# A change to a kernel

A Trainium2 kernel in raw Bass. Each change is traced through the code before it is run; then its result is given, and at the end why.

## The inputs

From the reference program:

~~~python
kernel_name = 'mk_prb_d1_jaxref_r4_a31bfd'
_drawn_inputs = setup_inputs
def setup_inputs(seed: int=0):
    np.random.seed(seed)
    _w = jnp.asarray
    def _L0_attn_setup():
        import jax, jax.numpy as jnp
        import numpy as np
        import math
        B, L, D_MODEL = (2, 512, 256)
        NUM_HEADS = 16
        FEATURE_DIM = 16
        HEAD_DIM = D_MODEL // NUM_HEADS
        EPS = 1e-12
        def taylor_exp(x):
            d = x.shape[-1]
            r2 = math.sqrt(2.0)
            rd = math.sqrt(d)
            rrd = math.sqrt(rd)
            x2 = (x[..., :, None] * x[..., None, :]).reshape(*x.shape[:-1], d * d) / r2
            ones = jnp.ones_like(x[..., :1])
            return jnp.concatenate([ones, x / rrd, x2 / rd], axis=-1)
        key = jax.random.key(seed)
        k0, k1, k2, k3, k4 = jax.random.split(key, 5)
        hidden_states = jax.random.normal(k0, (B, L, D_MODEL), dtype=jnp.float32)
        s = 1.0 / math.sqrt(D_MODEL)
        Wq = jax.random.normal(k1, (FEATURE_DIM * NUM_HEADS, D_MODEL), dtype=jnp.float32) * s
        Wk = jax.random.normal(k2, (FEATURE_DIM * NUM_HEADS, D_MODEL), dtype=jnp.float32) * s
        Wv = jax.random.normal(k3, (NUM_HEADS * HEAD_DIM, D_MODEL), dtype=jnp.float32) * s
        Wo = jax.random.normal(k4, (D_MODEL, NUM_HEADS * HEAD_DIM), dtype=jnp.float32) * s
        return {'hidden_states': hidden_states, 'Wq': Wq, 'Wk': Wk, 'Wv': Wv, 'Wo': Wo}
    _L0_attn_in = _L0_attn_setup()
    def _L0_ffn_setup():
        import jax, jax.numpy as jnp
        import numpy as np
        E = 8
        TOP_K = 2
        DIM = 256
        HID = 512
        key = jax.random.key(seed)
        k1, k2, k3, k4, k5 = jax.random.split(key, 5)
        s = 0.02
        x = jax.random.normal(k1, (2, 512, DIM), dtype=jnp.float32)
        Wg = jax.random.normal(k2, (DIM, E), dtype=jnp.float32) * s
        W1 = jax.random.normal(k3, (E, DIM, HID), dtype=jnp.float32) * s
        W2 = jax.random.normal(k4, (E, DIM, HID), dtype=jnp.float32) * s
        W3 = jax.random.normal(k5, (E, HID, DIM), dtype=jnp.float32) * s
        return {'x': x, 'Wg': Wg, 'W1': W1, 'W2': W2, 'W3': W3}
    _L0_ffn_in = _L0_ffn_setup()
    _d = {'L0_attn_hidden_states': _L0_attn_in['hidden_states'], 'L0_attn_Wq': _L0_attn_in['Wq'], 'L0_attn_Wk': _L0_attn_in['Wk'], 'L0_attn_Wv': _L0_attn_in['Wv'], 'L0_attn_Wo': _L0_attn_in['Wo'], 'L0_ffn_Wg': _L0_ffn_in['Wg'], 'L0_ffn_W1': _L0_ffn_in['W1'], 'L0_ffn_W2': _L0_ffn_in['W2'], 'L0_ffn_W3': _L0_ffn_in['W3']}
    _x0 = _d['L0_attn_hidden_states']
    _d['L0_attn_hidden_states'] = jax.random.normal(jax.random.fold_in(jax.random.key(seed), 1), (8, 512, 256), dtype=_x0.dtype)
    del _x0
    return _d
def setup_inputs(seed=0):
    import zlib
    import numpy as np
    out = dict(_drawn_inputs(seed))
    spreads = {}
    factors = {'L0_ffn_Wg': 3.884, 'L0_ffn_W1': 3.387, 'L0_ffn_W2': 3.356, 'L0_ffn_W3': 3.354}
    for name, (base, spread) in spreads.items():
        noise = np.random.default_rng([zlib.crc32(name.encode()), seed]).standard_normal(out[name].shape)
        drawn = base * np.exp(spread * noise) if base else spread * noise
        out[name] = jnp.asarray(drawn.astype(out[name].dtype))
    for name, factor in factors.items():
        out[name] = (out[name] * factor).astype(out[name].dtype)
    return out
~~~

## The kernel

This version passes the check below. Parts that the changes do not touch are left out, as marked.

~~~python
from contextlib import ExitStack
import concourse.bass as bass
from concourse import mybir
P = 128
NTOK = 4096
D = 256
NB = NTOK // P
NBATCH = 8
NE = 8
HID = 512
H = 16
NT = 2 * NB + NE - 1
NEG = -3.0e38
HA = 17
GR = 4
XW = D + NE + 8
VW = D + NE
PAIRS = 2 * NTOK // NBATCH
SPARE = 2 * NTOK
# ... lines 20 to 28 stand in the diff
I32 = mybir.dt.int32
U32 = mybir.dt.uint32
ALU = mybir.AluOpType
ACT = mybir.ActivationFunctionType
AX = mybir.AxisListType
# ... lines 34 to 36 left out
def slot_b(n):
    b, qd = divmod(n, 4)
    steps = [("T", b, 0)] if qd == 0 else []
    if n:
        steps.append(("t", (n - 1) // 4, (n - 1) % 4))
    if qd == 0:
        steps.append(("c", b, 2))
    elif qd == 1:
        steps += [("x", b + 1, 0), ("x", b + 1, 1)] if b < LAST else []
    elif qd == 2:
        steps += [("c", b + 1, 0)] if b < LAST else []
    else:
        steps.append(("y", b, 0))
        steps += [("c", b + 1, 1)] if b < LAST else []
    return steps
def slot_c(n):
    b, qd = divmod(n, 4)
    if qd == 0:
        return ([("y", b - 1, 1)] if b else []) + [("c", b, 3), ("r", b, 0)]
    if qd == 1:
        return ([("o", b - 1, 0)] if b else []) + ([("v", b + 1, 0), ("v", b + 1, 1)] if b < LAST else [])
    if qd == 2:
        return ([("v", b + 1, 2), ("v", b + 1, 3)] if b < LAST else []) + ([("o", b - 1, 1)] if b else [])
    return [("C", b + 1, 0)] if b < LAST else [("G", 0, 0)]
# ... lines 61 to 67 stand in the diff
    steps = list(FIRST)
    for n in range(NQ):
        steps += slot_a(n) + slot_b(n) + slot_c(n)
# ... lines 71 to 76 left out
def build(nc, x, wqk, wv, wo, w12, w3, out):
    with ExitStack() as ctx:
# ... lines 79 to 87 left out
            def take(self, name, words, dt=F32, shape=None):
                lo, self.at = self.at, self.at + -(-words // 8) * 8
                assert self.at <= self.hi, (name, self.at, self.hi)
                n = words * 2 if dt == BF16 else words
                t = nc.alloc_sbuf_tensor_at(name, [P, n], dt, offset=org + 4 * lo)[:, :]
                if shape is None:
                    return t
                dims = "abcdef"[:len(shape)]
                return t.rearrange(f"p ({' '.join(dims)}) -> p {' '.join(dims)}", **dict(zip(dims, shape)))
        keep = Region(0, 344)
        ident = keep.take("ident", P)
        glist = keep.take("glist", 72, I32)
        texp = keep.take("texp", 72, I32)
        km = keep.take("km", 2)
        pidx = keep.take("pidx", 2, I32)
        pf = keep.take("pf", 2)
        warm = keep.take("warm", 1)
        A0 = room - 49152
        B0, D0, E0 = A0 + 8192, A0 + 16384, A0 + 32768
        W3h = Region(A0, B0).take("w3h", 8192, F32R, (NE * 4, D))
        W3l = Region(B0, D0).take("w3l", 8192, F32R, (NE * 4, D))
        W3r = Region(B0, D0).take("w3r", 8192, F32, (NE * 4, D))
        W12h = Region(D0, E0).take("w12h", 16384, F32R, (NE * 4, HID))
        W12l = Region(E0, room).take("w12l", 16384, F32R, (NE * 4, HID))
        W12r = Region(E0, room).take("w12r", 16384, F32, (NE * 4, HID))
        banks = ctx.enter_context(nc.psum_tensor("banks", [P, 8, 512], F32))
# ... lines 114 to 121 left out
        rq = Region(344, A0)
        Ks = rq.take("Ks", 2048, F32, (2, 2, 512))
        below = rq.take("below", 128, F32, (4, 32))
        Cs = rq.take("Cs", 128, F32, (4, 32))
        CT = rq.take("CT", 16, F32, (4, 4))
# ... lines 127 to 132 stand in the diff
        cb = rq.take("cb", NE)
        off = rq.take("off", NE)
        sel = rq.take("sel", 64, F32, (NBATCH, NE))
        cumt = rq.take("cumt", NE)
        gapt = rq.take("gapt", NE)
        rown = rq.take("rown", P)
        lists = rq.take("lists", P)
# ... lines 140 to 153 left out
        rw = w3_lo(6, 8)
# ... lines 155 to 159 left out
        gt8 = rr.take("gt8", 64, F32, (NE, NE))
        step8 = rr.take("step8", 64, F32, (NBATCH, NE))
        iota = rr.take("iota", P)
        i128 = rr.take("i128", 32)
        ge8 = rr.take("ge8", 64, F32, (NE, NE))
# ... lines 165 to 168 left out
        i8m = rr.take("i8m", NE)
        tl = rr.take("tl", NE)
        end = rr.take("end", NE)
        of = rr.take("of", 4)
        ones = rw.take("ones", P)
# ... lines 174 to 180 stand in the diff
        wqk_r = rs.take("wqk_r", 1024, F32, (2, 512))
        wv_r = rs.take("wv_r", 2 * VW, F32, (2, VW))
        wo_r = rs.take("wo_r", 512, F32, (2, D))
        xa = [w12_lo(n).take(f"xa{i}", 1024, F32, (4, D)) for i, n in enumerate((8, 10, 13, 15))]
        r8 = Region(D0 + 8192, D0 + 11264)
        xb = [r8.take(f"xb{i}", 4 * XW, F32, (4, XW)) for i in range(2)]
        Wvh = r8.take("Wvh", 2 * VW, F32R, (2, VW))
        zero = r8.take("zero", XW)
        sm = r8.take("sm", 32, F32, (2, 4, 4))
        q9 = w12_lo(9)
        Wvl = q9.take("Wvl", 2 * VW, F32R, (2, VW))
        iota_i = q9.take("iota_i", P, I32)
        ids_i = q9.take("ids_i", 32, I32)
        st6 = q9.take("st6", 48, F32, (2, 4, 6))
        mv = q9.take("mv", 16, F32, (2, 4, 2))
        xTh = w12_hi(11).take("xTh", 1024, F32R, (2, 512))
        xTl = w12_lo(11).take("xTl", 1024, F32R, (2, 512))
        Wqh = w12_hi(12).take("Wqh", 1024, F32R, (2, 512))
# ... lines 199 to 203 left out
        Woh = r15.take("Woh", 512, F32R, (2, D))
        Wol = r15.take("Wol", 512, F32R, (2, D))
        i8 = iota[:, 0:NE]
        xs_d = nc.dram_tensor("xs_scr", (SPARE + P, XW), F32, kind="Internal").ap()
        xin = x.rearrange("(b i p) c -> b p i c", i=4, p=P)
        ores = out[0:NTOK, :].rearrange("(b i p) c -> b p i c", i=4, p=P)
        signals("c_ones", "c_id", "c_z", "c_cs0", "c_below", "c_one", "c_onesb", "c_trib", "c_iota", "c_ids", "c_p",
# ... lines 211 to 220 stand in the diff
            m, n = MISC[key]
            e.wait_ge(s[f"m{m}"], n)
# ... lines 223 to 226 left out
        def bb(ap, n=NB):
            return ap.unsqueeze(2).to_broadcast([P, n, NE])
        def be(ap, n=NB):
            return ap.unsqueeze(1).to_broadcast([P, n, NE])
        def unit(n):
            return slice(2 * n, 2 * n + 2)
        def rows(n):
            return slice(4 * n, 4 * n + 4)
        def x_landed(e, b):
            e.wait_ge(s[f"d_x{b % 4}"], 16 * (b // 4 + (b % 4 != 0)))
# ... lines 237 to 247 stand in the diff
                done(e, "o", b, h)
                e.dma_start(ores[b][:, 2 * h:2 * h + 2, :], xa[b % 4][:, 2 * h:2 * h + 2, :]).then_inc(s[f"d_o{b % 4}"], 16)
            def load_w12(n):
                e.dma_start(W12r[:, unit(n), :], w12[:, unit(n), :]).then_inc(s[f"d_w{n}"], 16)
            def load_w3(n):
                e.dma_start(W3r[:, rows(n), :], w3[:, rows(n), :]).then_inc(s[f"d_t{n}"], 16)
            for b in range(NBATCH):
                if b == 0:
                    e.wait_ge(s["v_wa"], 3)
                if b < 4:
                    load_w12(2 * b)
                if b == LAST:
                    e.wait_ge(s["p_qk"], 4 * NBATCH)
# ... lines 261 to 263 left out
                if b == LAST - 1:
                    e.wait_ge(s["p_v"], 4 * NBATCH)
# ... lines 266 to 291 left out
            e.wait_ge(s["p_t"], NQ)
# ... lines 293 to 295 left out
            e.wait_ge(s["v_te"], 1)
            load_w3(6)
            e.wait_ge(s["p_o"], 2 * NBATCH)
# ... lines 299 to 303 left out
        def gpsimd_program(e):
            e.memset(ones[:], 1.0).then_inc(s["c_ones"], 1)
            e.wait_ge(s["c_ones"], 1)
# ... lines 307 to 312 stand in the diff
            e.memset(below[:], 0.0).then_inc(s["c_below"], 1)
# ... lines 314 to 345 stand in the diff
                    e.wait_ge(s["p_gt"], t - GR + 1)
                e.indirect_dma_start(xg[:, t % GR, :], None, xs_d,
                                     bass.IndirectOffsetOnAxis(glist[:, t:t + 1].bitcast(U32), 0)).then_inc(s[f"d_g{t % GR}"], 16)
            def scatter(t):
# ... lines 350 to 353 left out
                    e.wait_ge(s["d_z"], 32)
                else:
# ... lines 356 to 365 stand in the diff
            e.wait_ge(s["d_xs1"], 512)
            e.wait_ge(s["d_z"], 32)
# ... lines 368 to 383 stand in the diff
                    if n >= 2 and h == 0:
                        e.wait_ge(s["p_av"], n - 1)
                    e.activation(T0[n % 2][:, 2 * h:2 * h + 2, :], banks[:, 2 * h:2 * h + 2, :], ACT.Square, scale=0.25,
# ... lines 387 to 394 left out
            def squares2(n):
                e.wait_ge(s["p_s"], 5 * n + 5)
                e.activation(T2[:], banks[:, 0:4, 0:256], ACT.Square, scale=0.25, bias=1.0).then_inc(s["a_s"], 1)
            def step(kind, b, k):
                if kind == "x":
                    e.wait_ge(s["p_x"], 2 * b + k + 1)
                    if b:
                        e.wait_ge(s["p_qk"], 4 * b)
                    e.activation(xTh[:, k, :], bank("x", b, k), ACT.Copy).then_inc(s["a_xh"], 1)
                elif kind == "c" and k % 2 == 0:
                    e.wait_ge(s["p_qk"], 4 * b + k + 1)
                    release(e.activation(Qs[k // 2][:], bank("c", b, k), ACT.Copy), "c", b, k)
                elif kind == "C":
                    e.wait_ge(s["p_c"], b + 1)
                    if b:
                        e.wait_ge(s["p_ct"], b)
                    else:
                        e.wait_ge(s["c_cs0"], 1)
                    release(e.activation(Cs[:, :, 0:HA], bank("C", b, 0)[:, 0:4 * HA].rearrange("p (r c) -> p r c", r=4),
                                         ACT.Copy), "C", b, 0)
                elif kind == "y":
                    e.wait_ge(s["p_y"], 2 * b + k + 1)
# ... lines 417 to 422 stand in the diff
            def w12_high(n):
                e.wait_ge(s[f"d_w{n}"], 16)
                e.activation(W12h[:, unit(n), :], W12r[:, unit(n), :], ACT.Copy).then_inc(s["a_wh"], 1)
# ... lines 426 to 437 stand in the diff
                b, qd = divmod(n, 4)
                squares0(n)
                for item in slot_a(n):
                    step(*item)
                if (b, qd) in W12_WITH:
                    u = W12_WITH[b, qd]
                    if u == 8:
                        e.wait_ge(s["p_x"], 2 * NBATCH - 2)
                        e.wait_ge(s["d_xs0"], 512)
                    elif u == 9:
# ... lines 448 to 459 stand in the diff
                e.wait_ge(s["p_gt"], t + 1)
                if t:
                    e.wait_ge(s["p_g"], t)
                e.activation(xgh[:], banks[:, 4, 0:256].rearrange("p (k n) -> p k n", k=2), ACT.Copy).then_inc(s["a_gt"], 1)
            def high_s(t):
# ... lines 465 to 467 left out
                e.activation(sTh[:], banks[:, 5, :], ACT.Copy).then_inc(s["a_st"], 1)
# ... lines 469 to 472 left out
            for t in range(NT + 1):
                if t >= 1:
                    high_s(t - 1)
                if t < NT:
                    e.wait_ge(s["p_h"], t + 1)
                    e.activation(hs[:], banks[:, 2 * (t % 2), :], ACT.Silu).then_inc(s["a_si"], 1)
                if t + 1 < NT:
                    expert_x(t + 1)
                if t + 1 < NE:
                    if t == 0:
                        e.wait_ge(s["p_av"], NQ)
                    w3_high(t + 1)
                if UNITS + t < 16:
                    if t == 2:
                        e.wait_ge(s["p_y"], 2 * NBATCH)
                    elif t == 3:
# ... lines 489 to 501 stand in the diff
                for t in range(4):
# ... lines 503 to 533 stand in the diff
            def w12_low(n):
                e.wait_ge(s["a_wh"], n + 1)
                e.tensor_tensor(W12l[:, unit(n), :], W12r[:, unit(n), :], W12h[:, unit(n), :].bitcast(F32),
                                ALU.subtract).then_inc(s["v_wl"], 1)
            def w3_low(n):
                e.wait_ge(s["a_th"], n + 1)
                e.tensor_tensor(W3l[:, rows(n), :], W3r[:, rows(n), :], W3h[:, rows(n), :].bitcast(F32),
                                ALU.subtract).then_inc(s["v_tl"], 1)
            def copy_yw(n):
# ... lines 543 to 546 left out
                e.tensor_tensor(yw[:, n % 2, :].rearrange("p (i m) -> p i m", i=4), banks[:, 4, :].rearrange("p (i m) -> p i m", i=4),
                                CT[:, n % 4, :].unsqueeze(2).to_broadcast([P, 4, P]), ALU.add).then_inc(s["v_yw"], 1)
            def normalise(b, qd):
# ... lines 550 to 553 left out
                e.tensor_scalar(rd[:, u], y4[:, :, :, 16], 2e-12, None, ALU.add).then_inc(s["v_rd"], 1)
# ... lines 555 to 557 left out
                if b:
                    e.wait_ge(s["p_y"], 2 * (b - 1) + qd // 2 + 1)
                i = e.tensor_tensor(yn[:, :, 64 * qd:64 * qd + 64].rearrange("p i (r c) -> p i r c", r=4), y4[:, :, :, 0:16],
                                    rd[:, u].unsqueeze(3).to_broadcast([P, 4, 4, 16]), ALU.mult)
                release(i, "t", b, qd)
            def step(kind, b, k):
                if kind == "x":
                    e.wait_ge(s["a_xh"], 2 * b + k + 1)
                    release(e.tensor_tensor(xTl[:, k, :], bank("x", b, k), xTh[:, k, :].bitcast(F32), ALU.subtract), "x", b, k)
                elif kind == "c" and k % 2:
                    e.wait_ge(s["p_qk"], 4 * b + k + 1)
                    if k == 1 and b:
                        e.wait_ge(s["p_s"], 5 * (4 * b - 2))
                    elif k == 3 and b:
                        e.wait_ge(s["p_s"], 5 * (4 * b))
                    e.wait_ge(s["c_km"], 1)
# ... lines 574 to 576 left out
                elif kind == "v":
                    e.wait_ge(s["p_v"], 4 * b + k + 1)
# ... lines 579 to 581 left out
                    e.tensor_copy(L[:, k, :], bank("v", b, k)[:, D:VW]).then_inc(s["v_rt"], 1)
# ... lines 583 to 595 left out
                elif kind == "G":
                    e.wait_ge(s["p_gl"], 1)
# ... lines 598 to 601 left out
                elif kind == "o":
                    e.wait_ge(s["p_o"], 2 * b + k + 1)
                    xr = xa[b % 4][:, 2 * k:2 * k + 2, :]
# ... lines 605 to 610 stand in the diff
                then(e.tensor_reduce(ix[:], eq[:], AX.X, ALU.min))
# ... lines 612 to 618 stand in the diff
                then(e.tensor_tensor(gx[:, 0, :], m12[:, 1], m12[:, 0], ALU.subtract), "v_d")
            def gates(b):
                w = xb[b % 2][:, :, D:D + NE]
                e.wait_ge(s["a_ex"], b + 1)
                then(e.tensor_scalar(gx[:, 1, :], gx[:, 0, :], 1.0, None, ALU.add))
                then(e.reciprocal(gx[:, 1, :], gx[:, 1, :]))
                then(e.tensor_tensor(gx[:, 2, :], gx[:, 0, :], gx[:, 1, :], ALU.mult))
                then(e.tensor_tensor(w, oh[:, 0], bb(gx[:, 1, :], 4), ALU.mult))
                then(e.tensor_tensor(eq[:], oh[:, 1], bb(gx[:, 2, :], 4), ALU.mult))
                then(e.tensor_tensor(w, w, eq[:], ALU.add), "v_cw")
            def places(b):
                o = bank("r", b, 0)
                e.wait_ge(s["p_rk"], b + 1)
# ... lines 632 to 641 left out
                then(e.tensor_scalar(slots[:, :, 4 * b:4 * b + 4], sf[:], float(PAIRS * b), None, ALU.add), "v_slots")
            def tiles():
                then(e.tensor_tensor(c32[:], cum[:, NBATCH, :].unsqueeze(2).to_broadcast([P, NE, 32]),
                                     i128[:].unsqueeze(1).to_broadcast([P, NE, 32]), ALU.is_gt))
                then(e.tensor_reduce(tl[:], c32[:], AX.X, ALU.add))
                then(e.tensor_scalar(tl[:], tl[:], 1.0, None, ALU.max))
# ... lines 648 to 654 stand in the diff
                then(e.tensor_scalar(rk[:, 1, :], i8, of[:, 0:1], None, ALU.is_equal))
                then(e.tensor_tensor(rk[:, 2, :], rk[:, 1, :], tl[:], ALU.mult))
# ... lines 657 to 674 stand in the diff
                then(e.tensor_tensor(cmp[:], iota[:, 0:72].unsqueeze(2).to_broadcast([P, 72, 7]),
                                     end[:, 0:7].unsqueeze(1).to_broadcast([P, 72, 7]), ALU.is_ge))
# ... lines 677 to 744 stand in the diff
                e.wait_ge(s["a_gt"], t + 1)
                e.tensor_tensor(xgl[:], banks[:, 4, 0:256].rearrange("p (k n) -> p k n", k=2), xgh[:].bitcast(F32),
                                ALU.subtract).then_inc(s["v_gt"], 1)
            def low_s(t):
                e.wait_ge(s["a_st"], t + 1)
                e.tensor_tensor(sTl[:], banks[:, 5, :], sTh[:].bitcast(F32), ALU.subtract).then_inc(s["v_st"], 1)
            def weigh_y(t):
# ... lines 752 to 755 left out
                e.tensor_scalar(yo[:, t % 2, :], banks[:, 6 + t % 2, 0:256], xg[:, t % GR, bass.ds(expert + D, 1)], None,
                                ALU.mult).then_inc(s["v_yo"], 1)
# ... lines 758 to 778 left out
        def tensor_program(e):
            def scores(n, part):
                b, qd = divmod(n, 4)
# ... lines 782 to 798 left out
            def attend(n):
                b, qd = divmod(n, 4)
# ... lines 801 to 814 left out
            def step(kind, b, k):
# ... lines 816 to 832 stand in the diff
                elif kind == "v":
                    for j in range(2):
                        done(e, "x", b, j)
                    e.wait_ge(s["v_wa"], 2)
# ... lines 837 to 840 left out
                    i.then_inc(s["p_v"], 1)
# ... lines 842 to 866 left out
                elif kind == "o":
                    for j in range(2):
                        done(e, "y", b, j)
                    e.wait_ge(s["v_wa"], 3)
# ... lines 871 to 876 left out
                elif kind == "r":
                    e.wait_ge(s["v_M"], b + 1)
# ... lines 879 to 883 left out
                    i.then_inc(s["p_rk"], 1)
                elif kind == "G":
                    e.wait_ge(s["v_li"], 1)
                    e.transpose(o[:, 0:P], lists[:], ident[:]).then_inc(s["p_gl"], 1)
            def free(key):
# ... lines 889 to 894 stand in the diff
                scores(n, 0)
# ... lines 896 to 907 left out
            def transpose_g(t):
                e.wait_ge(s[f"d_g{t % GR}"], 16 * (t // GR + 1))
                if t:
                    e.wait_ge(s["v_gt"], t)
# ... lines 912 to 980 left out
def kernel(L0_attn_hidden_states, L0_attn_Wq, L0_attn_Wk, L0_attn_Wv, L0_attn_Wo,
# ... lines 982 to 990 left out
    wq, wk, wv, wo = (np.asarray(w).T for w in (L0_attn_Wq, L0_attn_Wk, L0_attn_Wv, L0_attn_Wo))
    wqk = np.stack([stacked(wq), stacked(wk)], axis=2).reshape(D, 512)
# ... lines 993 to 1009 left out
~~~

## The check

Each version is built for the chip and then run in the instruction-level simulator with its race detector on. The run must end, and the outputs must be finite and agree with the reference within bounds. A version can fail by a data race, a semaphore race, a deadlock, NaN or inf, wrong values, a read of memory that it has not written, or a refusal by the build. The simulator fills memory that was never written with NaN and refuses most reads of bytes that still belong to an earlier tile. The race detector takes semaphore waits and drains, with what follows from them, as order. Queue order serves between TensorE's matmuls and transposes, except in the row-tile case below; on another engine it does not order a compute instruction's write after an earlier compute instruction's read, whatever the distance. It also counts as data races, when nothing orders them, two engines on one PSUM bank and 32-partition quadrant, reads included; two matmuls from different row tiles of one tiling mode into one bank and quadrant; and two Pool instructions in which different Q7 cores both read or both write the same 16 partitions, the cores being counted from each operand's start partition. A wait on an engine's compute instruction covers its earlier compute instructions. Most reads of SBUF or PSUM bytes last written under another tensor's name are refused, padding included.

## Change 1, to the kernel above

~~~diff
--- before.py
+++ after.py
@@ -20,9 +20,11 @@
 LAST = NBATCH - 1
 NQ = 4 * NBATCH
 UNITS = 10
-W12_BY_POOL = (12, 14)
+WARM = 20
+W12_BY_POOL = (0, 1, 2, 3, 4, 5, 6, 7, 12, 14)
 W12_WITH = {(1, 0): 0, (1, 2): 1, (2, 0): 2, (2, 2): 3, (3, 0): 4, (3, 2): 5, (4, 0): 6, (4, 2): 7, (6, 3): 8,
             (7, 3): 9}
+W12_POOL_WITH = {(1, 0): 0, (1, 3): 1, (2, 0): 2, (2, 3): 3, (3, 0): 4, (3, 3): 5, (4, 0): 6, (4, 3): 7}
 F32 = mybir.dt.float32
 BF16 = mybir.dt.bfloat16
 F32R = mybir.dt.float32r
@@ -61,7 +63,7 @@
 def sends_with(n):
     b, qd = divmod(n, 4)
     return (b, 4 * qd - 4, 4 * qd) if qd in (1, 2) else None
-FIRST = (("x", 0, 0), ("x", 0, 1), ("c", 0, 0), ("c", 0, 1))
+FIRST = (("x", 0, 0), ("x", 0, 1), ("c", 0, 1), ("c", 0, 0))
 END = (("t", LAST, 3), ("y", LAST, 1), ("o", LAST, 0), ("o", LAST, 1))
 def misc_uses():
     table, used = {}, [0, 0, 0]
@@ -127,6 +129,7 @@
         rd = rq.take("rd", 32, F32, (2, 4, 4))
         slots = rq.take("slots", 64, I32, (2, NB))
         cmp = rq.take("cmp", 72 * 7, F32, (72, 7))
+        part = rq.take("part", P)
         tf = rq.take("tf", 72)
         cum = rq.take("cum", 72, F32, (NE + 1, NE))
         gap = rq.take("gap", 64, F32, (NBATCH, NE))
@@ -174,7 +177,6 @@
         trib = rw.take("trib", P // 2, BF16)
         onesb = rw.take("onesb", P // 2, BF16)
         Mb = rw.take("Mb", 16, BF16)
-        part = rw.take("part", P)
         dummy = rw.take("dummy", P)
         sf = rr.take("sf", 8, F32, (2, 4))
         rs = Region(D0, D0 + 8192)
@@ -211,10 +213,10 @@
                 "c_km", "c_b4", "d_z", "d_wqk", "d_wv", "d_wo", *(f"d_xc{i}" for i in range(4)),
                 *(f"d_x{i}" for i in range(4)), "d_xs0", "d_xs1", *(f"d_o{i}" for i in range(4)),
                 *(f"d_w{i}" for i in range(16)), *(f"d_t{i}" for i in range(NE)),
-                "v_bn", "v_ag", "v_nt", "v_id", "c_pad", "v_xn", "p_x", "a_xh", "a_wa", "v_wa", "p_qk", "p_v",
+                "v_bn", "v_ag", "v_ve", "a_ln", "a_rt", "v_nt", "g_id", "c_const", "v_xn", "p_x", "a_xh", "a_wa", "v_wa", "p_qk", "p_v",
                 "p_s", "a_s", "g_mk", "p_av", "v_yw", "p_c", "p_ct", "p_t", "v_rd", "v_yn", "p_y", "a_yt", "p_o",
                 "m0", "m1", "m2", "a_wh", "v_wl", "g_wl", "a_th", "v_tl",
-                "v_rt", "v_M", "p_rk", "v_d", "a_ex", "v_slots", "v_te", "v_cw", "v_spare", "v_li", "p_gl", *(f"d_g{i}" for i in range(GR)), "p_gt", "a_gt", "v_gt", "p_h", "p_g",
+                "v_rt", "v_M", "p_rk", "v_d", "a_ex", "v_slots", "v_te", "v_cw", "v_li", "p_gl", *(f"d_g{i}" for i in range(GR)), "p_gt", "a_gt", "v_gt", "p_h", "p_g",
                 "a_si", "v_mu", "p_st", "a_st", "v_st", "p_yo", "v_yo", "d_sc")
         MISC, USED = misc_uses()
         def done(e, *key):
@@ -237,11 +239,14 @@
         def out_sent(e, b):
             e.wait_ge(s[f"d_o{b % 4}"], 32 * (b // 4 + 1))
         def sync_program(e):
-            for i in range(4):
+            for i in (0, 2):
                 e.dma_start(xa[0][:, i, :], xin[0][:, i, :]).then_inc(s[f"d_xc{i}"], 16)
-            for b in range(1, 4):
+            e.dma_start(wqk_r[:], wqk).then_inc(s["d_wqk"], 16)
+            e.dma_start(xa[1][:], xin[1]).then_inc(s["d_x1"], 16)
+            e.dma_start(wo_r[:], wo).then_inc(s["d_wo"], 16)
+            for b in (2, 3):
                 e.dma_start(xa[b][:], xin[b]).then_inc(s[f"d_x{b}"], 16)
-            e.wait_ge(s["v_spare"], 1)
+            e.wait_ge(s["c_z"], 2)
             e.dma_start(xs_d[SPARE:SPARE + P, :], zero[:]).then_inc(s["d_z"], 16)
             e.dma_start(out[NTOK:NTOK + P, :], zero[:, 0:D]).then_inc(s["d_z"], 16)
             def store_out(b, h):
@@ -307,6 +312,11 @@
             e.affine_select(out=ident[:], in_=ones[:], pattern=[[-1, P]], compare_op=ALU.is_equal, fill=0.0,
                             base=0, channel_multiplier=1).then_inc(s["c_id"], 1)
             e.iota(pidx[:, 0:1], pattern=[[0, 1]], base=0, channel_multiplier=1).then_inc(s["c_p"], 1)
+            e.iota(iota_i[:], pattern=[[1, P]], base=0, channel_multiplier=0).then_inc(s["c_iota"], 1)
+            e.iota(ids_i[:], pattern=[[P, NB]], base=0, channel_multiplier=1).then_inc(s["c_ids"], 1)
+            e.memset(onesb[:], 1.0).then_inc(s["c_onesb"], 1)
+            e.affine_select(out=trib[:], in_=ones[:], pattern=[[1, P]], compare_op=ALU.is_gt, fill=0.0,
+                            base=0, channel_multiplier=-1).then_inc(s["c_trib"], 1)
             for u in range(2):
                 e.memset(vau[u].rearrange("p i h c -> p (i h) c")[:, :, 16:17], 1.0).then_inc(s["c_one"], 1)
             e.memset(Cs[:], 0.0).then_inc(s["c_cs0"], 1)
@@ -314,32 +324,52 @@
             e.wait_ge(s["c_below"], 1)
             for j in range(4):
                 e.memset(below[:, j, j:4], 1.0).then_inc(s["c_below"], 1)
+            e.wait_ge(s["c_iota"], 1)
+            e.tensor_copy(iota[:], iota_i[:]).then_inc(s["c_const"], 1)
+            e.memset(cum[:, 0, :], 0.0).then_inc(s["c_const"], 1)
+            e.wait_ge(s["c_const"], 2)
+            e.tensor_scalar(i8m[:], i8, -8.0, None, ALU.add).then_inc(s["c_const"], 1)
+            e.tensor_tensor(gt8[:], bb(i8, NE), be(i8, NE), ALU.is_gt).then_inc(s["c_const"], 1)
+            e.tensor_tensor(ge8[:], bb(i8, NE), be(i8, NE), ALU.is_ge).then_inc(s["c_const"], 1)
+            e.tensor_scalar(i128[:], iota[:, 0:32], 128.0, None, ALU.mult).then_inc(s["c_const"], 1)
+            e.tensor_scalar(dummy[:], iota[:], float(SPARE), None, ALU.add).then_inc(s["c_const"], 1)
+            for u in range(2):
+                e.memset(xb[u][:, :, D + NE:XW], 0.0).then_inc(s["c_const"], 1)
             e.memset(zero[:], 0.0).then_inc(s["c_z"], 1)
-            for u in range(2):
-                e.memset(xb[u][:, :, D + NE:XW], 0.0).then_inc(s["c_pad"], 1)
-            e.memset(onesb[:], 1.0).then_inc(s["c_onesb"], 1)
-            e.affine_select(out=trib[:], in_=ones[:], pattern=[[1, P]], compare_op=ALU.is_gt, fill=0.0,
-                            base=0, channel_multiplier=-1).then_inc(s["c_trib"], 1)
-            e.iota(iota_i[:], pattern=[[1, P]], base=0, channel_multiplier=0).then_inc(s["c_iota"], 1)
-            e.iota(ids_i[:], pattern=[[P, NB]], base=0, channel_multiplier=1).then_inc(s["c_ids"], 1)
+            e.wait_ge(s["c_z"], 1)
+            e.iota(zero[:, D + NE:D + NE + 1].bitcast(I32), pattern=[[0, 1]], base=NTOK, channel_multiplier=1).then_inc(s["c_z"], 1)
             def mask(n):
                 for v, sq in ((T0[n % 2][:, :, 0:P], 2), (T1[:, :, 0:P], 4), (T1[:, :, 384:512], 4), (T2[:, :, 0:P], 5)):
                     e.wait_ge(s["a_s"], 5 * n + sq)
                     e.affine_select(out=v, in_=v, pattern=[[0, 4], [1, P]], compare_op=ALU.is_ge, fill=-1.0, base=0,
                                     channel_multiplier=-1).then_inc(s["g_mk"], 1)
+            def number(b):
+                e.wait_ge(s["c_ids"], 1)
+                e.wait_ge(s["c_const"], 9)
+                if b >= 2:
+                    e.wait_ge(s[f"d_xs{b % 2}"], 128 * (b // 2))
+                e.tensor_copy(xb[b % 2][:, :, D + NE].bitcast(I32), ids_i[:, 4 * b:4 * b + 4]).then_inc(s["g_id"], 1)
+                e.wait_ge(s["g_id"], b + 1)
             def send(b, i0, i1):
-                e.wait_ge(s["v_xn"], b + 1)
-                e.wait_ge(s["v_id"], b + 1)
+                if i0 == 0:
+                    number(b)
+                e.wait_ge(s["v_xn"], 4 * b + 4)
                 e.wait_ge(s["v_slots"], b + 1)
                 e.wait_ge(s["v_cw"], b + 1)
                 for i in range(i0, i1):
                     k, blk = divmod(i, 4)
                     e.indirect_dma_start(xs_d, bass.IndirectOffsetOnAxis(slots[:, k, 4 * b + blk:4 * b + blk + 1].bitcast(U32), 0),
                                          xb[b % 2][:, blk, :], None).then_inc(s[f"d_xs{b % 2}"], 16)
+            def w12_low(n):
+                e.wait_ge(s["a_wh"], n + 1)
+                e.tensor_tensor(W12l[:, unit(n), :], W12r[:, unit(n), :], W12h[:, unit(n), :].bitcast(F32),
+                                ALU.subtract).then_inc(s["g_wl"], 1)
             for n in range(NQ):
                 mask(n)
                 if sends_with(n):
                     send(*sends_with(n))
+                if divmod(n, 4) in W12_POOL_WITH:
+                    w12_low(W12_POOL_WITH[divmod(n, 4)])
             def gather(t):
                 if t >= GR:
                     e.wait_ge(s["d_sc"], 16 * (t - GR + 1))
@@ -356,10 +386,6 @@
                     e.wait_ge(s["d_sc"], 16 * t)
                 e.indirect_dma_start(out, bass.IndirectOffsetOnAxis(xg[:, t % GR, D + NE:D + NE + 1].bitcast(U32), 0), yo[:, t % 2, :], None,
                                      compute_op=ALU.add).then_inc(s["d_sc"], 16)
-            def w12_low(n):
-                e.wait_ge(s["a_wh"], n + 1)
-                e.tensor_tensor(W12l[:, unit(n), :], W12r[:, unit(n), :], W12h[:, unit(n), :].bitcast(F32),
-                                ALU.subtract).then_inc(s["g_wl"], 1)
             done(e, "G", 0, 0)
             e.wait_ge(s["p_s"], 5 * NQ)
             e.wait_ge(s["d_xs0"], 512)
@@ -368,16 +394,16 @@
             for t in range(GR):
                 gather(t)
             for t in range(NT):
-                if t and t + GR <= NT:
-                    gather(t + GR - 1)
                 if UNITS + t in W12_BY_POOL:
                     w12_low(UNITS + t)
                 scatter(t)
+                if t and t + GR <= NT:
+                    gather(t + GR - 1)
             e.wait_ge(s["d_sc"], 16 * NT)
         def scalar_program(e):
-            e.dma_start(wqk_r[:], wqk).then_inc(s["d_wqk"], 16)
+            for i in (1, 3):
+                e.dma_start(xa[0][:, i, :], xin[0][:, i, :]).then_inc(s[f"d_xc{i}"], 16)
             e.dma_start(wv_r[:], wv).then_inc(s["d_wv"], 16)
-            e.dma_start(wo_r[:], wo).then_inc(s["d_wo"], 16)
             def squares0(n):
                 for h in range(2):
                     e.wait_ge(s["p_s"], 5 * n + h + 1)
@@ -417,6 +443,12 @@
                     if b:
                         e.wait_ge(s["p_o"], 2 * b)
                     e.activation(yTh[:, k, :], bank("y", b, k), ACT.Copy).then_inc(s["a_yt"], 1)
+            def root(b):
+                u = b % 2
+                e.wait_ge(s["v_ve"], b + 1)
+                e.activation(sm[:, u, 1, :], sm[:, u, 0, :], ACT.Ln).then_inc(s["a_ln"], 1)
+                e.wait_ge(s["a_ln"], b + 1)
+                e.activation(sm[:, u, 1, :], sm[:, u, 1, :], ACT.Exp, scale=-0.5).then_inc(s["a_rt"], 1)
             def exponent(b):
                 e.wait_ge(s["v_d"], b + 1)
                 e.activation(gx[:, 0, :], gx[:, 0, :], ACT.Exp).then_inc(s["a_ex"], 1)
@@ -426,12 +458,15 @@
             def w3_high(n):
                 e.wait_ge(s[f"d_t{n}"], 16)
                 e.activation(W3h[:, rows(n), :], W3r[:, rows(n), :], ACT.Copy).then_inc(s["a_th"], 1)
+            root(0)
             e.wait_ge(s["d_wqk"], 16)
             e.activation(Wqh[:], wqk_r[:], ACT.Copy).then_inc(s["a_wa"], 1)
             e.wait_ge(s["d_wv"], 16)
             e.activation(Wvh[:], wv_r[:], ACT.Copy).then_inc(s["a_wa"], 1)
             for item in FIRST:
                 step(*item)
+                if item == ("x", 0, 1):
+                    root(1)
             e.wait_ge(s["d_wo"], 16)
             e.activation(Woh[:], wo_r[:], ACT.Copy).then_inc(s["a_wa"], 1)
             for n in range(NQ):
@@ -448,12 +483,16 @@
                         e.wait_ge(s["p_x"], 2 * NBATCH)
                         e.wait_ge(s["d_xs1"], 512)
                     w12_high(u)
+                if qd == 0 and b:
+                    exponent(b)
                 squares1(n)
+                if qd == 2 and b < NBATCH - 2:
+                    root(b + 2)
+                elif n == 0:
+                    exponent(0)
                 for item in slot_b(n):
                     step(*item)
                 squares2(n)
-                if qd == 0:
-                    exponent(b)
                 for item in slot_c(n):
                     step(*item)
             def expert_x(t):
@@ -489,13 +528,13 @@
                         e.wait_ge(s["p_o"], 2 * NBATCH)
                     w12_high(UNITS + t)
         def vector_program(e):
-            count = {"v_rt": 0, "v_M": 0, "v_d": 0, "v_slots": 0, "v_te": 0, "v_cw": 0, "v_spare": 0,
-                     "v_li": 0, "v_nt": 0}
+            count = {"v_rt": 0, "v_M": 0, "v_d": 0, "v_slots": 0, "v_te": 0, "v_cw": 0, "v_li": 0,
+                     "v_nt": 0}
             def then(instruction, name="v_rt"):
                 count[name] += 1
                 instruction.then_inc(s[name], 1)
                 e.wait_ge(s[name], count[name])
-            def stats(b):
+            def sums(b):
                 u = b % 2
                 if b:
                     x_landed(e, b)
@@ -503,31 +542,28 @@
                     if b == 0:
                         e.wait_ge(s[f"d_xc{t}"], 16)
                     e.bn_stats(st6[:, u, t, :], xa[b % 4][:, t, :]).then_inc(s["v_bn"], 1)
+            def variance(b):
+                u = b % 2
                 e.wait_ge(s["v_bn"], 4 * b + 4)
                 for t in range(4):
                     e.bn_aggr(mv[:, u, t, :], st6[:, u, t, :]).then_inc(s["v_ag"], 1)
                 e.wait_ge(s["v_ag"], 4 * b + 4)
+                e.tensor_scalar(sm[:, u, 0, :], mv[:, u, :, 1], 1e-5, None, ALU.add).then_inc(s["v_ve"], 1)
             def rsqrt(b):
                 u = b % 2
                 v, r, a = sm[:, u, 0, :], sm[:, u, 1, :], sm[:, u, 2, :]
-                then(e.tensor_scalar(v, mv[:, u, :, 1], 1e-5, None, ALU.add), "v_nt")
-                then(e.tensor_scalar(a.bitcast(I32), v.bitcast(I32), 1, None, ALU.logical_shift_right), "v_nt")
-                then(e.tensor_scalar(r.bitcast(I32), a.bitcast(I32), -1.0, float(0x5F3759DF), ALU.mult, ALU.add), "v_nt")
-                for _ in range(3):
-                    then(e.scalar_tensor_tensor(a, v, -0.5, r, ALU.mult, ALU.mult), "v_nt")
-                    then(e.tensor_tensor(a, a, r, ALU.mult), "v_nt")
-                    then(e.scalar_tensor_tensor(r, a, 1.5, r, ALU.add, ALU.mult), "v_nt")
+                e.wait_ge(s["a_rt"], b + 1)
+                then(e.scalar_tensor_tensor(a, v, -0.5, r, ALU.mult, ALU.mult), "v_nt")
+                then(e.tensor_tensor(a, a, r, ALU.mult), "v_nt")
+                then(e.scalar_tensor_tensor(r, a, 1.5, r, ALU.add, ALU.mult), "v_nt")
             def norm_x(b):
                 u = b % 2
                 if b >= 2:
                     e.wait_ge(s["p_x"], 2 * (b - 2) + 2)
                     e.wait_ge(s[f"d_xs{u}"], 128 * (b // 2))
                 for t in range(4):
-                    i = e.tensor_scalar(xb[u][:, t, 0:D], xa[b % 4][:, t, :], mv[:, u, t, 0:1], sm[:, u, 1, t:t + 1],
-                                        ALU.subtract, ALU.mult)
-                i.then_inc(s["v_xn"], 1)
-            def ids(b):
-                e.tensor_copy(xb[b % 2][:, :, D + NE].bitcast(I32), ids_i[:, 4 * b:4 * b + 4]).then_inc(s["v_id"], 1)
+                    e.tensor_scalar(xb[u][:, t, 0:D], xa[b % 4][:, t, :], mv[:, u, t, 0:1], sm[:, u, 1, t:t + 1],
+                                    ALU.subtract, ALU.mult).then_inc(s["v_xn"], 1)
             def w_low(n, lo, raw, hi):
                 e.wait_ge(s["a_wa"], n)
                 e.tensor_tensor(lo[:], raw[:], hi[:].bitcast(F32), ALU.subtract).then_inc(s["v_wa"], 1)
@@ -605,6 +641,7 @@
                     release(e.tensor_tensor(xr, bank("o", b, k).rearrange("p (i c) -> p i c", i=2), xr, ALU.add), "o", b, k)
             def top(b, k):
                 e.wait_ge(s["v_rt"], count["v_rt"])
+                e.wait_ge(s["c_const"], 9)
                 then(e.tensor_reduce(m12[:, k], L[:], AX.X, ALU.max))
                 then(e.tensor_tensor(eq[:], L[:], bb(m12[:, k], 4), ALU.is_equal))
                 then(e.tensor_tensor(eq[:], eq[:], be(i8m[:], 4), ALU.mult))
@@ -612,7 +649,7 @@
                 then(e.tensor_tensor(oh[:, k], be(i8m[:], 4), bb(ix[:], 4), ALU.is_equal))
                 if k == 0:
                     then(e.scalar_tensor_tensor(L[:], oh[:, 0], NEG, L[:], ALU.mult, ALU.add))
-                    return
+            def both(b):
                 if b:
                     e.wait_ge(s["p_rk"], b)
                 then(e.tensor_tensor(Mb[:].rearrange("p (b e) -> p b e", e=NE), oh[:, 0], oh[:, 1], ALU.add), "v_M")
@@ -648,7 +685,7 @@
                 then(e.tensor_tensor(ge8[:], ge8[:], be(tl[:], NE), ALU.mult))
                 then(e.tensor_reduce(end[:], ge8[:], AX.X, ALU.add))
                 then(e.tensor_tensor(tl[:], end[:], tl[:], ALU.subtract))
-            def rows_of_tiles():
+            def tile_starts():
                 then(e.tensor_scalar(rk[:, 0, :], end[:], pf[:, 0:1], None, ALU.is_le))
                 then(e.tensor_reduce(of[:, 0:1], rk[:, 0, :], AX.X, ALU.add))
                 then(e.tensor_scalar(of[:, 0:1], of[:, 0:1], 7.0, None, ALU.min))
@@ -657,18 +694,23 @@
                 then(e.tensor_reduce(of[:, 1:2], rk[:, 2, :], AX.X, ALU.add))
                 then(e.tensor_scalar(of[:, 1:2], of[:, 1:2], -128.0, pf[:, 1:2], ALU.mult, ALU.add))
                 then(e.tensor_scalar(rown[:], iota[:], of[:, 1:2], None, ALU.add))
+            def tile_gaps():
                 then(e.tensor_tensor(sel[:], cum[:, 1:NE + 1, :], be(rk[:, 1, :], NE), ALU.mult))
                 then(e.tensor_reduce(cumt[:], sel[:], AX.X, ALU.add))
                 then(e.tensor_copy(step8[:, 0:1, :], gap[:, 0:1, :]))
                 then(e.tensor_tensor(step8[:, 1:NE, :], gap[:, 1:NE, :], gap[:, 0:NE - 1, :], ALU.subtract))
-            def rows_by_batch():
                 then(e.tensor_tensor(sel[:], step8[:], be(rk[:, 1, :], NE), ALU.mult))
                 then(e.tensor_reduce(gapt[:], sel[:], AX.X, ALU.add))
-                then(e.tensor_scalar(lists[:], rown[:], gapt[:, 0:1], None, ALU.add))
-                for b in range(1, NBATCH):
-                    then(e.tensor_scalar(part[:], rown[:], cumt[:, b - 1:b], gapt[:, b:b + 1], ALU.is_ge, ALU.mult))
-                    then(e.tensor_tensor(lists[:], lists[:], part[:], ALU.add))
-                then(e.tensor_tensor(lists[:], lists[:], dummy[:], ALU.subtract))
+            def tile_rows(h):
+                half = slice(64 * h, 64 * h + 64)
+                c64 = cmp[:, 0:64, :]
+                then(e.tensor_tensor(c64, rown[:, half].unsqueeze(2).to_broadcast([P, 64, 7]),
+                                     cumt[:, 0:7].unsqueeze(1).to_broadcast([P, 64, 7]), ALU.is_ge))
+                then(e.tensor_tensor(c64, c64, gapt[:, 1:8].unsqueeze(1).to_broadcast([P, 64, 7]), ALU.mult))
+                then(e.tensor_reduce(part[:, half], c64, AX.X, ALU.add))
+            def all_rows():
+                then(e.scalar_tensor_tensor(lists[:], rown[:], gapt[:, 0:1], dummy[:], ALU.add, ALU.subtract))
+                then(e.tensor_tensor(lists[:], lists[:], part[:], ALU.add))
                 then(e.scalar_tensor_tensor(lists[:], rown[:], cumt[:, NE - 1:NE], lists[:], ALU.is_lt, ALU.mult))
                 then(e.tensor_tensor(lists[:], lists[:], dummy[:], ALU.add), "v_li")
             def experts():
@@ -677,68 +719,79 @@
                 then(e.tensor_reduce(tf[:], cmp[:], AX.X, ALU.add))
                 then(e.tensor_copy(texp[:], tf[:]), "v_te")
             e.memset(banks[:, 4, :], 0.0).then_inc(s["c_b4"], 1)
-            stats(0)
-            rsqrt(0)
-            norm_x(0)
             e.wait_ge(s["c_p"], 1)
             then(e.tensor_scalar(pidx[:, 1:2], pidx[:, 0:1], 4, 1, ALU.logical_shift_right, ALU.bitwise_and))
             then(e.tensor_copy(km[:, 1:2], pidx[:, 1:2]))
             then(e.tensor_copy(pf[:, 0:1], pidx[:, 0:1]))
             then(e.tensor_scalar(pf[:, 1:2], pf[:, 0:1], 128.0, None, ALU.mult))
             e.tensor_scalar(km[:, 0:1], km[:, 1:2], -1.0, 1.0, ALU.mult, ALU.add).then_inc(s["c_km"], 1)
+            sums(0)
+            variance(0)
+            rsqrt(0)
+            norm_x(0)
             w_low(1, Wql, wqk_r, Wqh)
-            w_low(2, Wvl, wv_r, Wvh)
             for item in FIRST:
                 step(*item)
-            stats(1)
-            w_low(3, Wol, wo_r, Woh)
-            rsqrt(1)
-            norm_x(1)
-            e.wait_ge(s["c_iota"], 1)
-            then(e.tensor_copy(iota[:], iota_i[:]))
-            then(e.tensor_scalar(dummy[:], iota[:], float(SPARE), None, ALU.add))
-            then(e.memset(cum[:, 0, :], 0.0))
-            then(e.tensor_tensor(gt8[:], bb(i8, NE), be(i8, NE), ALU.is_gt))
-            e.wait_ge(s["c_z"], 1)
-            then(e.tensor_scalar(zero[:, D + NE:D + NE + 1].bitcast(I32), pf[:, 0:1], float(NTOK), None, ALU.add), "v_spare")
-            e.wait_ge(s["c_ids"], 1)
-            e.wait_ge(s["c_pad"], 2)
-            ids(0)
-            ids(1)
-            then(e.tensor_scalar(i8m[:], i8, -8.0, None, ALU.add))
-            then(e.tensor_scalar(i128[:], iota[:, 0:32], 128.0, None, ALU.mult))
-            then(e.tensor_tensor(ge8[:], bb(i8, NE), be(i8, NE), ALU.is_ge))
+                if item == ("x", 0, 1):
+                    w_low(2, Wvl, wv_r, Wvh)
+                    sums(1)
+                    variance(1)
+                    rsqrt(1)
+                    norm_x(1)
+            def before_b(n):
+                b, qd = divmod(n, 4)
+                if n == 0:
+                    top(0, 0)
+                    top(0, 1)
+                    both(0)
+                elif qd == 1:
+                    gates(b)
+                elif qd == 2 and b < NBATCH - 2:
+                    variance(b + 2)
+                elif qd == 3 and b < LAST:
+                    top(b + 1, 1)
+                elif n == NQ - 2:
+                    tile_gaps()
+                elif n == NQ - 1:
+                    experts()
+            def after_b(n):
+                if n == NQ - 3:
+                    tiles()
+                elif n == NQ - 2:
+                    tile_rows(0)
+            def after_c(n):
+                b, qd = divmod(n, 4)
+                if n == 0:
+                    w_low(3, Wol, wo_r, Woh)
+                elif qd == 1 and b < NBATCH - 2:
+                    sums(b + 2)
+                elif qd == 2 and b < LAST:
+                    top(b + 1, 0)
+                    if b < NBATCH - 2:
+                        rsqrt(b + 2)
+                elif qd == 3 and b < LAST:
+                    both(b + 1)
+                    if b < NBATCH - 2:
+                        norm_x(b + 2)
+                elif n == NQ - 3:
+                    tile_starts()
+                elif n == NQ - 2:
+                    tile_rows(1)
+                    all_rows()
+                if (b, qd) in W12_WITH and W12_WITH[b, qd] not in W12_BY_POOL:
+                    w12_low(W12_WITH[b, qd])
             for n in range(NQ):
-                b, qd = divmod(n, 4)
                 if n:
                     copy_yw(n - 1)
                 for item in slot_a(n):
                     step(*item)
-                if n == 0:
-                    top(0, 0)
-                    top(0, 1)
-                for item in slot_b(n) + slot_c(n):
+                before_b(n)
+                for item in slot_b(n):
                     step(*item)
-                if qd == 0:
-                    gates(b)
-                if b < NBATCH - 2:
-                    if qd == 1:
-                        stats(b + 2)
-                        rsqrt(b + 2)
-                    elif qd == 3:
-                        norm_x(b + 2)
-                        ids(b + 2)
-                if qd >= 2 and b < LAST:
-                    top(b + 1, qd - 2)
-                if (b, qd) in W12_WITH:
-                    w12_low(W12_WITH[b, qd])
-                if n == NQ - 4:
-                    tiles()
-                elif n == NQ - 3:
-                    rows_of_tiles()
-                    rows_by_batch()
-                elif n == NQ - 2:
-                    experts()
+                after_b(n)
+                for item in slot_c(n):
+                    step(*item)
+                after_c(n)
             copy_yw(NQ - 1)
             step("t", LAST, 3)
             def expert_x(t):
@@ -816,17 +869,18 @@
                 free((kind, b, k))
                 o = bank(kind, b, k)
                 if kind == "x":
-                    e.wait_ge(s["v_xn"], b + 1)
                     e.wait_ge(s["c_id"], 1)
                     for t in range(4):
+                        e.wait_ge(s["v_xn"], 4 * b + t + 1)
                         i = e.transpose(o[:, t * P:(t + 1) * P], xb[b % 2][:, t, k * P:(k + 1) * P], ident[:])
                     i.then_inc(s["p_x"], 1)
                 elif kind == "c":
-                    for j in range(2):
-                        done(e, "x", b, j)
                     e.wait_ge(s["v_wa"], 1)
                     for j in range(2):
+                        e.wait_ge(s["a_xh"], 2 * b + j + 1)
                         for q, (ai, wi) in enumerate(PARTS):
+                            if q == 2:
+                                done(e, "x", b, j)
                             i = e.matmul(o, (Wqh, Wql)[wi][:, j, k * P:(k + 1) * P], (xTh, xTl)[ai][:, j, :],
                                          start=(j == 0 and q == 0), stop=(j == 1 and q == 2))
                     i.then_inc(s["p_qk"], 1)
@@ -889,6 +943,9 @@
                 m, n = MISC[key]
                 if n > 1:
                     e.wait_ge(s[f"m{m}"], n - 1)
+            e.wait_ge(s["c_id"], 1)
+            for _ in range(WARM):
+                e.transpose(banks[:, 0, 0:P], ident[:], ident[:])
             for item in FIRST:
                 step(*item)
             for n in range(NQ):
~~~

### Trace

**Step 1. The hunks, in order.**
- Constants: `WARM = 20`; `W12_BY_POOL` gains units 0 to 7; `W12_POOL_WITH` gives their slots.
- `FIRST`: ("c",0,1) now precedes ("c",0,0). This touches the misc PSUM banks, `p_qk` and `MISC`.
- `part` (128 words) moves from `rw` to `rq`.
- Semaphores: `v_ve`, `a_ln`, `a_rt`, `g_id`, `c_const` are new; `v_id`, `c_pad`, `v_spare` go.
- Sync and scalar loads are redistributed; the `zero` stores wait on `c_z` 2.
- Pool makes the constants, the spare ids and the row ids (`number`), and does `w12_low` 0 to 7; `scatter` comes before `gather`.
- Scalar: `root` (Ln, Exp) is added; `exponent` moves.
- Vector: `stats` splits into `sums` and `variance`; `rsqrt` has one Newton step; the routing work is respread over `before_b`, `after_b`, `after_c`; `v_xn` counts 4 per batch.
- Tensor: per-`t` `v_xn` waits; "c" waits `a_xh` and takes `done` only at `q == 2`; warm transposes go into bank 0.

**Step 2. Pool constants.**
`c_const` rises: iota copy 1, `cum` memset 2, wait 2, then `i8m` 3, `gt8` 4, `ge8` 5, `i128` 6, `dummy` 7, the two `xb` pads 8 and 9. `top` and `number` wait 9. Do `i8m` and `gt8` read a finished `iota`? Yes, through `e.wait_ge(s["c_const"], 2)`. All operands are SBUF, starting at partition 0. `zero` is memset, `c_z` 1 is waited, then the iota raises it to 2, and sync waits 2. The spare ids NTOK + p match the removed expression. `trib` reads `ones` after the `c_ones` wait.

**Step 3. Row ids.**
`sends_with` gives (b,0,4) at qd 1 and (b,4,8) at qd 2, so `number(b)` runs once, before the first scatter. For b = 2 it waits `d_xs0` at 128, which is eight scatters of 16 from batch 0. For b = 7 it waits `d_xs1` at 384, the total of batches 1, 3, 5. The column it writes is outside those of `norm_x` and `gates`. `e.wait_ge(s["g_id"], b + 1)` precedes the DMA, and `send` waits `v_xn` at 4b+4, all four block rows.

**Step 4. The inverse root.**
`sums(0)` leaves `v_bn` at 4, `variance(0)` leaves `v_ag` at 4 and `v_ve` at 1; scalar `root(0)` raises `a_ln` and `a_rt`; `rsqrt(0)` waits `a_rt` 1. exp(-0.5 ln v) with a Newton step gives v^-0.5. Can `variance(2)` overwrite `sm[:,0,0]` while `root(0)` reads it? `rsqrt(0)` had waited `a_rt` 1, which covers both activations. Does it overwrite `mv` under `norm_x(0)`? Later `then` waits on the vector engine cover that read. For the circular question: `root(b+2)` holds scalar after `squares1(n)`, while vector reaches `variance` in `before_b`, ahead of slot b of the same n. No printed wait there goes back to scalar's later work.

**Step 5. W12 units.**
`w12_low(0)` on Pool at n = 4 waits `a_wh` 1; scalar raises it in n = 4 before `squares1`. Unit 1 is high at (1,2) and low at (1,3); unit 7 is high at (4,2), low at (4,3). The vector excludes Pool's units. `w12_high(0)` overwrites `wqk_r`'s bytes: it waits `d_w0`, and that load follows sync's `v_wa` 3, so every `w_low` read is over. The PE waits on `g_wl` and `v_wl` are in lines left out and are not judged.

**Step 6. Start of the tensor queue.**
The warm transposes wait `c_id` and read only `ident`. Bank 0's later TensorE writes follow in queue order. The vector memset goes to bank 4, so the banks do not meet. In "x" each transpose waits `v_xn` at 4b+t+1, which matches one increment per `t`.

**Step 7. The tensor "c" step.**
For (0,1): `a_xh` 1 guards `xTh[:,0]`; `done("x",0,j)` comes at q = 2, for `xTl`. That suits a `PARTS` whose third pair alone names `xTl`; the tuple itself is not printed. The completion is `i.then_inc(s["p_qk"], 1)`, one increment per step, whichever `k` it is.

**Step 8. Who consumes `p_qk` after the reorder?**
TensorE now runs c(0,1) and then c(0,0). So `p_qk` = 1 means c(0,1) is finished, and `p_qk` = 2 means c(0,0) is finished.
- Vector, k = 1: `e.wait_ge(s["p_qk"], 4 * b + k + 1)` = 2. It waits for both; safe.
- Scalar, k = 0: the same formula = 1. It is met by c(0,1), while c(0,0) is still to be multiplied. Scalar then runs `e.activation(Qs[0][:], bank("c", 0, 0), ACT.Copy)`.

Does something else order scalar after c(0,0)? Its queue before this holds `root(0)`, `Wqh`, `Wvh`, x(0,0), x(0,1), `root(1)`, with waits `p_x` 1 and 2, `v_ve` 1 and 2, `a_ln` 1 and 2, and load semaphores. `v_ve` 2 comes from `variance(1)`, which vector issues before its own "c" step, so it does not carry `p_qk` 2. No wait in that chain names c(0,0)'s matmuls.

**Step 9. Is the order held elsewhere, or in later batches?**
Later steps run c(b,2) in slot b, c(b,3) in slot c, c(b+1,0) at qd 2, c(b+1,1) at qd 3, so 4b+k+1 agrees there. Only `FIRST` is out of order. Scalar's x(0,1) does not help, since TensorE issues c(0,0) after x(0,1). The PSUM page makes TensorE writing and ScalarE reading one bank and quadrant at once a collision, and requires a semaphore between them. The pair TensorE write to bank c(0,0) and scalar read of it is unordered on every schedule. Its data would also be the bank's older content if read early.

**Step 10. Remaining places.**
`tile_rows` uses `cmp[:, 0:64]`, and `experts` reuses `cmp` later behind `then` waits. The sum over seven thresholds equals the old loop over b = 1 to 7. `part`'s growth of 128 words in `rq` cannot be totalled, since `room` and some takes are not printed. The exponent at qd 0 precedes `gates` at qd 1, with `v_d` raised in `both(b)` one slot earlier, or in `before_b(0)`.

**Step 11. Weighing.**
The routing, id and root changes close on their waits. The reorder of `FIRST` leaves scalar's `p_qk` 1 wait satisfied by the wrong product. It is at the kernel's start and independent of timing for a detector built on semaphore order. The forecast is a data race on the PSUM bank of c(0,0), with wrong values a less likely label for the same fault.

Verdict before the run: it fails with a data race (chance of passing: 4 in 100).

### Result

The version was refused by the build.

~~~text
AssertionError: tensor_tensor on nc.gpsimd: is_gt with in0 dt.float32, in1 dt.float32 and out dt.float32 has no Pool-engine datapath: with a floating-point out the Pool engine runs only pow, or add, subtract and mult on floating-point inputs (neuron-cc: NCC_IBIR766 "the Pool engine only supports pow/add/subtract/mult for float TensorTensor", or NCC_IXCG966 / NCC_IXCG083 when in0 is a 32- or 64-bit integer); use nc.vector.tensor_tensor
  line 1064, in kernel: build(nc, *args)
  line 1034, in build: block.gpsimd(gpsimd_program)
  line 332, in gpsimd_program: e.tensor_tensor(gt8[:], bb(i8, NE), be(i8, NE), ALU.is_gt).then_inc(s["c_const"], 1)
~~~

## Trying a fix

The message refuses `is_gt` in a Pool `tensor_tensor` with floating-point inputs and output, at `gt8`. The change moved that table and its `is_ge` twin, `ge8`, from Vector to Pool. A repair must supply 1 where i > j, or i >= j, and 0 elsewhere. `affine_select` over `ones`, a form Pool already uses, keeps them there and keeps nine `c_const` increments. Two other faults need mending. Step 8 found Scalar's `p_qk` wait of 1 met by c(0,1); it needs 2, while Vector's c(0,1) needs 1. Also, `number(7)` now reads `ids_i` at n = 29, but Sync's `p_v` wait of 32 can pass once n = 26 has run, and likely frees `q9` for a load. Numbering at quarter 3 restores the former place.

~~~diff
--- before.py
+++ after.py
@@ -330,6 +330,8 @@
             e.wait_ge(s["c_const"], 2)
             e.tensor_scalar(i8m[:], i8, -8.0, None, ALU.add).then_inc(s["c_const"], 1)
-            e.tensor_tensor(gt8[:], bb(i8, NE), be(i8, NE), ALU.is_gt).then_inc(s["c_const"], 1)
-            e.tensor_tensor(ge8[:], bb(i8, NE), be(i8, NE), ALU.is_ge).then_inc(s["c_const"], 1)
+            for table, op in ((gt8, ALU.is_gt), (ge8, ALU.is_ge)):
+                e.affine_select(out=table[:], in_=ones[:, 0:NE * NE].rearrange("p (a b) -> p a b", a=NE),
+                                pattern=[[1, NE], [-1, NE]], compare_op=op, fill=0.0, base=0,
+                                channel_multiplier=0).then_inc(s["c_const"], 1)
             e.tensor_scalar(i128[:], iota[:, 0:32], 128.0, None, ALU.mult).then_inc(s["c_const"], 1)
             e.tensor_scalar(dummy[:], iota[:], float(SPARE), None, ALU.add).then_inc(s["c_const"], 1)
@@ -352,6 +354,4 @@
                 e.wait_ge(s["g_id"], b + 1)
             def send(b, i0, i1):
-                if i0 == 0:
-                    number(b)
                 e.wait_ge(s["v_xn"], 4 * b + 4)
                 e.wait_ge(s["v_slots"], b + 1)
@@ -365,6 +365,10 @@
                 e.tensor_tensor(W12l[:, unit(n), :], W12r[:, unit(n), :], W12h[:, unit(n), :].bitcast(F32),
                                 ALU.subtract).then_inc(s["g_wl"], 1)
+            number(0)
+            number(1)
             for n in range(NQ):
                 mask(n)
+                if n % 4 == 3 and n // 4 < NBATCH - 2:
+                    number(n // 4 + 2)
                 if sends_with(n):
                     send(*sends_with(n))
@@ -429,5 +433,5 @@
                     e.activation(xTh[:, k, :], bank("x", b, k), ACT.Copy).then_inc(s["a_xh"], 1)
                 elif kind == "c" and k % 2 == 0:
-                    e.wait_ge(s["p_qk"], 4 * b + k + 1)
+                    e.wait_ge(s["p_qk"], max(4 * b + k + 1, 2))
                     release(e.activation(Qs[k // 2][:], bank("c", b, k), ACT.Copy), "c", b, k)
                 elif kind == "C":
@@ -602,5 +606,5 @@
                     release(e.tensor_tensor(xTl[:, k, :], bank("x", b, k), xTh[:, k, :].bitcast(F32), ALU.subtract), "x", b, k)
                 elif kind == "c" and k % 2:
-                    e.wait_ge(s["p_qk"], 4 * b + k + 1)
+                    e.wait_ge(s["p_qk"], 4 * b + k + 1 if b or k > 1 else 1)
                     if k == 1 and b:
                         e.wait_ge(s["p_s"], 5 * (4 * b - 2))
~~~

The two selects give the comparison tables without a float comparison in Pool's `tensor_tensor`, and both `p_qk` waits now name the right product. `number(b + 2)` runs after all eight scatters of batch b are issued, so its wait can be met. The build had passed the `take` calls, so `part` fits. The risk lies in another refused Pool form, such as a later constant, and in the left-out W12 waits and `PARTS`. A pass is somewhat more likely than not. Chance of passing: 62 in 100.

The patched version passed the check.

The run confirms that the build accepts both `affine_select` tables and that the whole patch passes; it was not run on a chip. The patch cures the fault and keeps the tables on Pool. No run tested the `p_qk` or `number` hunks alone. The latter rests on a guess at left-out loads, and makes Pool wait for a batch's scatters before later masks. Vector, their former engine, was another place for the tables.

## Why change 1 failed

The deciding rule comes from the message: with a floating-point output, Pool's `tensor_tensor` runs only `pow`, or `add`, `subtract` and `mult` on floating-point inputs. Before the change these comparisons ran on Vector, where the message sends them.

For the `p_qk` waits the rule is that a count names a product only in the order in which TensorE makes them; before the change, `FIRST` had c(0,0) first. No run showed that race.

On a chip. The build refuses this version, so no program exists and nothing reaches a chip.

The trace in hindsight. Step 2 went wrong. It counted `gt8` and `ge8` as `c_const` 4 and 5 and found that "All operands are SBUF, starting at partition 0". Memory and start partition were tested; whether Pool runs `is_gt` on float32 was assumed. The printed code showed the engine (`e` in `gpsimd_program`), the operation and the types (`F32` in the `take` of `gt8` and `ge8`, and by the default of `take` for `iota`).

Steps 8 and 9 named a second fault, which the printed waits support; the build ended before it could be run. The patched version does not have it: scalar waits for 2 before reading c(0,0), and vector for 1 before c(0,1). Step 11 ranked that race first, although a refusal by the build comes before any simulated order.

Step 3 checked the columns that `number` writes and its scatter counts. It did not ask how long `ids_i`, taken from `q9`, keeps its bytes. Whether a load could overtake `number(7)` rests on left-out lines, and no run shows it.

To carry over. When a `tensor_tensor` moves from VectorE to Pool, check its ALU operation together with its input and output types against what Pool runs. A float32 `is_gt` is refused there, where `subtract` is allowed.
